# A change to a kernel

A Trainium2 kernel in raw Bass. Each change is traced through the code before it is run; then its result is given, and at the end why.

## The inputs

From the reference program:

~~~python
kernel_name = 'mk_decoder_preln_d1_seqx_r4_887ef1'
~~~

The reference program's inputs, by name, type and shape:

~~~text
x: float32 [8, 112, 512]
ctx_512: float32 [8, 375, 128]
L0_attn_Wq: float32 [512, 512]
L0_attn_Wk: float32 [128, 512]
L0_attn_Wv: float32 [128, 512]
L0_attn_Wp: float32 [512, 512]
L0_xattn_Wq: float32 [2048, 512]
L0_xattn_w_kc_q: float32 [16, 128, 384]
L0_xattn_w_kc_kv: float32 [16, 128, 128]
L0_xattn_W_qr: float32 [16, 384, 64]
L0_xattn_W_kr: float32 [16, 128, 64]
L0_xattn_Wo: float32 [512, 2048]
L0_ffn_gate: float32 [8, 512]
L0_ffn_expert_bias: float32 [8]
L0_ffn_w1: float32 [8, 256, 512]
L0_ffn_w2: float32 [8, 512, 256]
L0_ffn_w3: float32 [8, 256, 512]
L0_ffn_shared_w1: float32 [256, 512]
L0_ffn_shared_w2: float32 [512, 256]
L0_ffn_shared_w3: float32 [256, 512]
~~~

## The kernel

This version passes the check below. Parts that the changes do not touch are left out, as marked.

~~~python
from contextlib import ExitStack
from dataclasses import dataclass
import concourse.bass as bass
from concourse import mybir
F32 = mybir.dt.float32
F32R = mybir.dt.float32r
BF16 = mybir.dt.bfloat16
F16 = mybir.dt.float16
I32 = mybir.dt.int32
U32 = mybir.dt.uint32
ALU = mybir.AluOpType
ACT = mybir.ActivationFunctionType
X = mybir.AxisListType.X
B, T, C = 8, 112, 512
# ... lines 15 to 21 left out
L, LC = 375, 3
LP = L // LC
# ... lines 24 to 26 left out
HALF = B // 2
# ... lines 28 to 34 left out
ROW = C + 32
# ... lines 36 to 41 left out
def wait(eng, sem, value):
    if not (isinstance(value, int) and value <= 0):
        eng.wait_ge(sem, value)
# ... lines 45 to 48 left out
class Chain:
    def __init__(self, eng, sem):
        self.eng, self.sem, self.base, self.n = eng, sem, 0, 0
    def loop(self, base):
        self.base, self.n = base, 0
    def link(self, ins):
        self.n += 1
        ins.then_inc(self.sem, 1)
        self.eng.wait_ge(self.sem, self.base + self.n)
# ... lines 58 to 69 left out
def norm_scales(eng, own, norm, bs, steps=rsqrt_steps):
# ... lines 71 to 80 left out
def rsqrt(dve, link, var, y, t, y_i, var_i, steps=rsqrt_steps):
# ... lines 82 to 109 left out
def pick(dve, own, r, bias):
# ... lines 111 to 115 left out
    dve.wait_ge(own.sem, own.base + own.n)
# ... lines 117 to 119 left out
    dve.wait_ge(own.sem, own.base + own.n)
def mark(dve, own, r, iota, both_ready):
# ... lines 122 to 126 left out
    dve.wait_ge(own.sem, own.base + own.n)
# ... lines 128 to 159 left out
def build(nc, a, out):
    with ExitStack() as keep:
# ... lines 162 to 166 left out
        x_all = sb("x_all", [128, B, C])
        x_sb = x_all[0:T, :, :]
# ... lines 169 to 180 left out
        kept.update((name, sb(name, [T, EXPERTS])) for name in ("first", "limit", "jump"))
        kept.update(fxn_ready=sem("fxn_ready"), ends=sb("ends", [1, 2, EXPERTS]), shift=sb("shift_a", *ROUTE_SHAPES["weight"]))
# ... lines 183 to 187 left out
        kvn_dram = nc.dram_tensor("kvn_dram", (B, LP, LC, XD), F32).ap()
        kvt_dram = nc.dram_tensor("kvt_dram", (B, 128, 2, LE), F32).ap()
        aw_dram = nc.dram_tensor("aw_dram", (PAIRS, 128, C), F32).ap()
        slots_dram = nc.dram_tensor("slots_dram", (BLOCKS * 128, ROW), BF16).ap()
# ... lines 192 to 196 left out
        dve_chain = sem("dve_chain")
# ... lines 198 to 200 left out
        with ExitStack() as ctx:
            w13, w2, rows_a, spent = attention(nc, a, sem, sb, ctx, ident, x_all, x_sb, xn2_hl, w_raw, p_raw, mask, stats_all, ow_dram, kvn_dram, kvt_dram, aw_dram,
                      sw_raw, sw_hl, sd_raw, sd_hl, dve_chain, chain_end, slots_dram, done_dram, w13_dram, w2_dram, w_cast, rows_laid,
                      norm, small, kept, both_ready, rows_ready, s_ps, gu_done, norm0_ready, w_loaded)
        sb("shared_room", [128, 6 * KC * HID])
        experts(nc, a, sem, sb, ident, x_sb, xn2_hl, sw_hl, sd_hl, stats_all, dve_chain, chain_end, slots_dram, done_dram, w13_dram, w2_dram,
                w_cast, xg_late, norm, small, kept, both_ready, rows_ready, rows_a, s_ps, gu_done, norm0_ready, w_loaded, w13, w2, spent, out)
def attention(nc, a, sem, sb, ctx, ident, x_all, x_sb, xn2_hl, w_raw, p_raw, mask, stats_all, ow_dram, kvn_dram, kvt_dram, aw_dram,
              sw_raw, sw_hl, sd_raw, sd_hl, dve_chain, chain_end, slots_dram, done_dram, w13_dram, w2_dram, w_cast, rows_laid,
# ... lines 210 to 216 left out
    OT = 8 * T
    TILES = OT // 128
    ATILES = 4
    SLOTS = 9
    PSCALE = 2.0 ** 15
    PIECE = 128 - T
    OWN = T - (HALF - 1) * PIECE
# ... lines 224 to 227 left out
    def tile(name, shape, dt=F32):
        return sb(name, shape, dt, ctx)
# ... lines 230 to 240 left out
    with ExitStack() as room:
# ... lines 242 to 245 left out
        ctx_raw, kvn_sb = pairs("ctx_raw", [LP, LC, XD], F32, room), pairs("kvn_sb", [LP, LC, XD], F32, room)
        kcos, ksin, rot_t = (sb(name, [LP, LC, XD], F32, room) for name in ("kcos", "ksin", "rot_t"))
        kvn_sq, kvt_hl = sb("kvn_sq", [LP, 2, LC, XD], F32, room), sb("kvt_hl", [128, 2, LE], F32R, room)
# ... lines 249 to 260 left out
    qt_hl = tile("qt_hl", [128, 2, HALF, OT], F32R)
# ... lines 262 to 268 left out
    def context_tiles(s):
        kvr.append(tile(f"kvr{s}", [LP, LC * XD]))
        kvn.append(tile(f"kvn{s}", [LP, 2, LC * XD], F16))
# ... lines 272 to 285 left out
    ow.update((p, tile(f"ow{p}", [128, 2, 2, C], F16)) for p in (4, 5))
    with ExitStack() as room:
        sb("rows_gap", [128, ROWS_AT], BF16, room)
# ... lines 289 to 295 stand in the diff
    context_tiles(3)
    kvt.append(tile("kvt3", [128, 2, LE], F32R))
    xprob.update((z, tile(f"xprob{z}", [128, LE])) for z in range(7, SLOTS))
# ... lines 299 to 318 left out
    scale, rest, orest = tile("scale", [128, B + 1]), tile("rest", [128, B + 1]), tile("orest", [128, B])
    back, edge = tile("back", [128, B]), tile("edge", [128, 2])
    nmax, esum, erec = tile("nmax", [128, SLOTS]), tile("esum", [128, SLOTS]), tile("erec", [128, SLOTS])
    f_ps = [ctx.enter_context(nc.psum_tensor(f"f_ps{z}", [128, 512], F32)) for z in range(2)]
    b_ps = [ctx.enter_context(nc.psum_tensor(f"k_ps{z}", [128, 512], F32)) for z in range(2)]
    turn_ps = (f_ps[0][:, :], f_ps[1][:, :], s_ps[:, 3])
    c_ps, o_ps = b_ps
# ... lines 326 to 359 left out
    def cols(bank, rows=128):
        return bank[0:rows, 0:HT].rearrange("p (k t) -> p k t", k=KC)
# ... lines 362 to 370 left out
    xpv_done, xc_high, xc_low = sem("xpv_done"), sem("xc_high"), sem("xc_low")
    out_done, x_added = sem("xout_done"), sem("x_added")
# ... lines 373 to 404 left out
    def gives(m):
        return m % HALF == 0 and m < HALF * SHARED_TURNS
    def takes(m):
        return m % HALF > 0 and 0 <= m < HALF * SHARED_TURNS
# ... lines 409 to 414 stand in the diff
        return HALF * (n // (HALF * OCTS)) + n % HALF + 1
    def use(n, name):
        return sum(len(ring(m)) for m in range(n)) + ring(n).index(name)
# ... lines 418 to 421 left out
    def turned_cols(part):
        return slice(0, ATILES * 128) if part == "A" else slice(ATILES * 128, OT)
# ... lines 424 to 429 left out
    def batch(n):
        return HALF * (n // (HALF * OCTS)) + n % HALF
    with nc.Block() as block:
        @block.sync
        def _(sp):
# ... lines 435 to 460 left out
            def lent(half, z):
                b = HALF * half
                return x_all[OWN + z * PIECE:OWN + (z + 1) * PIECE, b, :], x_all[T:128, b + z + 1, :]
            def lend_tokens(half):
                for z in range(HALF - 1):
# ... lines 466 to 472 stand in the diff
            load_x(0)
            sp.dma_start(ident[:, :], a["ident"]).then_inc(const_loaded, 16)
# ... lines 475 to 536 left out
            for u in range(TURNS):
# ... lines 538 to 553 left out
                if u == 1:
                    sp.wait_ge(blank_ready, 2)
                    rows = slots_dram.rearrange("(j p) c -> p j c", p=128)
                    sp.dma_start(rows[:, :, 0:C], blank[:, :].bitcast(BF16).unsqueeze(1).broadcast_to([128, BLOCKS, C])).then_inc(rows_laid, 16)
                    sp.dma_start(rows[:, :, C:ROW].bitcast(I32), spare[:, :, :]).then_inc(rows_laid, 16)
# ... lines 559 to 580 left out
        def _(pe):
# ... lines 582 to 585 left out
            def scores_weight(p):
                pe.wait_ge(raw_m_loaded, 16 * p + 16)
                wait(pe, s_shifted, p)
# ... lines 589 to 612 left out
            def turn_context(b):
                pe.wait_ge(rot_done, b + 1)
                pe.wait_ge(b_copied, 2 * b + 1)
                for c in range(LC):
                    mm = pe.transpose(s_ps[:, 1, c * LP:(c + 1) * LP], kvn_sb[b % 2][:, c, :], ident[0:LP, 0:LP])
                mm.then_inc(kt_done, 1)
            def turn_x(i, q):
                pe.wait_ge(xn_ready, 2 * i + q + 1)
                wait(pe, qkt_copied, 4 * i)
# ... lines 622 to 667 left out
            def turn_probs(i, q):
                c = 2 * (i - 1) + q
                pe.wait_ge(p_ready, c + 1)
                if q == 0:
                    wait(pe, x2_low, c)
# ... lines 673 to 720 left out
            def x_take(n, name):
                wait(pe, emptied, use(n, name) - 2)
# ... lines 723 to 746 left out
            def x_scores(n, k):
# ... lines 748 to 753 left out
                wait(pe, xexp_done, g - 2)
                if (n, k) == (0, 1):
                    pe.wait_ge(scaled, 1)
                rows = slice(k * 128, (k + 1) * 128)
                mm3(pe, s_bank(n, k)[:, 0:LE], (qt_hl[:, 0, s, rows], qt_hl[:, 1, s, rows]),
# ... lines 759 to 767 left out
                    mm = pe.transpose(bank[0:LP, j * 128:(j + 1) * 128], xprob[slot(n - 1, k)][:, c * LP:(c + 1) * LP],
                                      ident[:, :])
                mm.then_inc(filled, 1)
# ... lines 771 to 777 stand in the diff
                    pe.wait_ge(kvn_low, kvn_count(n - 1))
                kv = kvn[(n - 1) % HALF]
                tok = slice(q * HT, (q + 1) * HT)
                for c in range(LC):
                    pe.wait_ge(emptied, use(n, f"{'AB'[q]}{c}") + 1)
                    mm = mm3(pe, c_ps[:, 0:HT], (kv[:, 0, c * XD:(c + 1) * XD], kv[:, 1, c * XD:(c + 1) * XD]),
                             (pt_hl[:, c, 0, tok], pt_hl[:, c, 1, tok]), start=(c == 0), stop=(c == LC - 1))
                mm.then_inc(xpv_done, 1)
            def x_project(m, i):
                if m < 0:
                    return
                q = i // 2
# ... lines 790 to 798 stand in the diff
                if gives(m):
                    mm = head_pair(p, q, i, m in (0, HALF))
                else:
                    for j in range(2):
# ... lines 803 to 805 left out
                        mm = mm3(pe, o_ps[0:rows, :], (ctx_hl[q][:, 0, h, 0:rows], ctx_hl[q][:, 1, h, 0:rows]),
                                 (ow[p][:, 0, j, :], ow[p][:, 1, j, :]), start=(i == 0 and j == 0), stop=(i == 3 and j == 1))
                mm.then_inc(out_done, 1)
            def head_pair(p, q, i, fresh):
                if p >= EARLY and fresh:
                    pe.wait_ge(ow_late, low_count(p, 1))
                for w, (x, y) in enumerate(((0, 0), (0, 1), (1, 0))):
                    for j in range(2):
                        mm = pe.matmul(o_ps[j * OWN:(j + 1) * OWN, :], ctx_hl[q][:, x, 2 * (i % 2) + j, 0:OWN], ow[p][:, y, j, :],
# ... lines 815 to 1014 left out
        def _(act):
            def x_high(i, q):
                act.wait_ge(xt_done, 2 * i + q + 1)
                act.copy(xt_hl[q][:, 0], cols(f_ps[q])).then_inc(xt_high, 1)
            def copy_v(i, q):
                b = 2 * i + q
                act.wait_ge(qkv_done, 2 * b + 2)
                wait(act, pv_done, b - 3)
                act.copy(v_sb[b % 4][:, :, :],
                         f_ps[1][0:T, 128:256].rearrange("p (g d) -> p g d", g=GROUPS)).then_inc(v_copied, 1)
            def copy_qk(i, q):
                for bank, dst in ((0, qt), (1, kt)):
                    act.wait_ge(qkt_done, 2 * (2 * i + q) + bank + 1)
                    wait(act, s_done, 2 * i + q)
                    act.copy(dst[:, :, :], cols(f_ps[bank])).then_inc(qkt_copied, 1)
            def exp(i, q):
                act.wait_ge(s_shifted, 2 * i + q + 1)
                act.activation(prob[q][:, :, :, :], prob[q][:, :, :, :], ACT.Exp, scale=SCALE).then_inc(s_exp, 1)
            def copy_probs(i, q):
                c = 2 * (i - 1) + q
                wait(act, pv_done, c)
                for j in range(PER):
                    act.wait_ge(pt_done, 4 * c + j + 1)
                    act.copy(probt[:, j],
                             b_ps[(j + q) % 2][0:T, 0:HT].rearrange("p (g t) -> p g t", g=GROUPS)).then_inc(pt_copied, 1)
            def heads_high(i, q):
                act.wait_ge(pv_done, 2 * (i - 1) + q + 1)
                act.copy(ot_hl[q][:, 0], cols(b_ps[q])).then_inc(ot_high, 1)
            def x2_part_high(i, q):
                c = 2 * (i - 1) + q
                act.wait_ge(x2t_done, c + 1)
                act.copy(x2_part(0, c), cols(b_ps[q])).then_inc(x2_high, 1)
            def copy_scores_weight(p):
                act.wait_ge(mt_done, p + 1)
                wait(act, tm_done, p)
                act.copy(mt_sb[:, :], s_ps[:, 0, 0:XK]).then_inc(mt_copied, 1)
            def copy_out_weight(p, i):
                if i == 0:
                    wait(act, b_stored, 16 * p)
                    wait(act, osq_done, p)
                act.wait_ge(b_done, 2 * p + i + 1)
                act.copy(bw_sb[:, i, :], s_ps[:, 1 + i, :]).then_inc(b_copied, 1)
            def copy_turned_scores_weight(p):
                act.wait_ge(tm_done, p + 1)
                act.copy(m_sb[:, :], s_ps[:, 0, 128:256]).then_inc(m_copied, 1)
            def copy_turned_query_weight(p):
                act.wait_ge(ta_done, p + 1)
                wait(act, a_stored, 16 * p)
                act.copy(aw_sb[:, :], s_ps[:, 0, :]).then_inc(a_ready, 1)
            def copy_query_weight(p):
                act.wait_ge(at_done, p + 1)
                wait(act, ta_done, p)
                act.copy(at_sb[:, :], s_ps[:, 3, :]).then_inc(at_copied, 1)
# ... lines 1068 to 1075 left out
            def context_turned_high(b):
                act.wait_ge(kt_done, b + 1)
                wait(act, kvt_stored, 16 * b)
                act.copy(kvt_hl[:, 0, 0:L], s_ps[:, 1, 0:L]).then_inc(kvt_high, 1)
            def high(n, name, dst, src):
                act.wait_ge(filled, use(n, name) + 1)
                act.copy(dst, src).then_inc(high_copied, 1)
# ... lines 1083 to 1095 left out
            def x_probs_high(n, part, c):
                if n:
                    name = f"{part}{c}"
                    act.wait_ge(filled, use(n, name) + 1)
                    act.activation(pt_hl[:, c, 0, turned_cols(part)], bank_of(n, name)[0:LP, 0:width(part)], ACT.Copy,
                                   scale=PSCALE).then_inc(high_copied, 1)
            def x_context_high(n, q):
                if n:
# ... lines 1104 to 1115 stand in the diff
                act.activation(xprob[z][:, 0:L], s_bank(n, k)[:, 0:L], ACT.Exp, bias=nmax[:, z:z + 1],
                               accum_out=esum[:, z:z + 1]).then_inc(xexp_done, 1)
            def x_query_weights_high(u, i):
                if u < TURNS:
                    act.wait_ge(qw_loaded[i], 32 * u + 32)
                    act.copy(qw[:, i, 0, :], qw_raw[:, i, 1, :]).then_inc(qw_high, 1)
# ... lines 1122 to 1124 left out
            def out_weights_high(p):
                if p < EARLY:
                    act.wait_ge(ow_scaled, p + 1)
                    act.copy(ow[p][:, 0], ow_raw[p % 2][:, :, :]).then_inc(ow_high, 1)
                else:
                    act.wait_ge(ow_loaded[p % 2], 16 * (p // 2) + 16)
                    act.activation(ow[p][:, 0], ow_raw[p % 2][:, :, :], ACT.Copy, scale=scale[:, B:B + 1]).then_inc(ow_high, 1)
            def context_split_high(n):
                half, s, m = n // (HALF * OCTS), n % HALF, batch(n)
# ... lines 1134 to 1139 left out
                act.activation(kvn[s][:, 0, :], kvr[s][:, :], ACT.Copy, scale=scale[0:LP, m:m + 1]).then_inc(kvn_high, 1)
            def shared_high(part):
                act.wait_ge(sw_loaded if part else sd_loaded, 16)
                act.copy(SHARED[part][1], SHARED[part][0]).then_inc(sh_high, 1)
            def tokens_high(b):
# ... lines 1145 to 1147 left out
                act.copy(xt0[:, :, :], cols(bank_of(n, name)))
                act.copy(x2_part(0, b), cols(bank_of(n, name))).then_inc(high_copied, 1)
            def second_high(b):
                name = f"X{b}"
                act.wait_ge(filled, use(AT[name], name) + 1)
                act.copy(x2_part(0, b), cols(bank_of(AT[name], name))).then_inc(high_copied, 1)
            def score_exp(b):
# ... lines 1155 to 1157 left out
                act.activation(bank[0:T, EXPERTS:2 * EXPERTS], bank[0:T, 0:EXPERTS], ACT.Exp, scale=-1.0).then_inc(high_copied, 1)
            def lay_first_rows():
                act.wait_ge(both_ready, 2)
                for b in range(HALF):
                    for r in range(IN_ATTENTION[b]):
                        act.activation(rows_a[:, b, r, 0:C], x_sb[:, b, :], ACT.Identity, bias=kept["shift"][:, r, b:b + 1],
                                       scale=kept["weight"][:, r, b:b + 1]).then_inc(rows_ready, 1)
# ... lines 1165 to 1204 left out
            def later_step(n):
# ... lines 1206 to 1212 left out
                x_probs_high(n, "B", 0)
                exps(n, 3)
                if s >= 2:
# ... lines 1216 to 1221 stand in the diff
                weights_high(HIGH_AFTER, n, "B1")
                exps(n, 5)
# ... lines 1224 to 1234 left out
            def last_step(n):
                for c in range(LC):
# ... lines 1237 to 1244 left out
            for k in range(KC):
                if k % 2 == 0:
                    act.wait_ge(wqkv_loaded[k // 2], 16)
                act.copy(wqkv_hl[:, 0, k, :], w_raw[:, k, :]).then_inc(wqkv_high, 1)
# ... lines 1249 to 1251 left out
            for i in range(ROUNDS):
# ... lines 1253 to 1301 left out
                if i == 0:
                    act.wait_ge(wp_loaded, 16)
                    act.copy(wp_hl[:, 0], p_raw[:, :, :]).then_inc(wp_high, 1)
# ... lines 1305 to 1336 left out
        def _(dve):
            own = Chain(dve, dve_chain)
            def layernorm(b0, dst, ready):
                dve.wait_ge(x1_added, b0 + 2)
                for q in range(2):
                    dve.bn_stats(stats[:, q, :], x_sb[:, b0 + q, :]).then_inc(dve_chain, 1)
                own.n += 2
                dve.wait_ge(dve_chain, own.base + own.n)
                for q in range(2):
                    dve.bn_aggr(var[:, q, :], stats[:, q, :]).then_inc(dve_chain, 1)
                own.n += 2
                dve.wait_ge(dve_chain, own.base + own.n)
                own.link(dve.tensor_copy(vv[:, :], var[:, :, 1]))
                rsqrt(dve, own.link, vv[:, :], rstd[:, :], newt[:, :], rstd[:, :].bitcast(I32), vv[:, :].bitcast(I32))
                wait(dve, x2t_done, b0)
                for q in range(2):
                    dve.tensor_scalar(dst[q][:, :], x_sb[:, b0 + q, :], var[:, q, 0:1], rstd[:, q:q + 1],
                                      ALU.subtract, ALU.mult).then_inc(ready, 1)
            def first_stats(b0, b1):
                for b in range(b0, b1):
                    if b % 2 == 0:
                        dve.wait_ge(x_loaded[b // 2], 16)
                    dve.bn_stats(stats_all[:, b, :], x_sb[:, b, :]).then_inc(dve_chain, 1)
                    own.n += 1
                dve.wait_ge(dve_chain, own.n)
                aggregate(dve, stats_all, first, slice(b0, b1), aggregated)
            def first_norm(i):
                wait(dve, xt_done, 2 * i)
                wait(dve, norm0_ready, min(i, 2))
                for q in range(2):
                    b = 2 * i + q
                    dve.tensor_scalar(xn[q][:, :], x_sb[:, b, :], mean1[:, b, 0:1], rstd1[:, b:b + 1],
                                      ALU.subtract, ALU.mult).then_inc(xn_ready, 1)
            def x_low(i, q):
                dve.wait_ge(xt_high, 2 * i + q + 1)
                dve.tensor_tensor(xt_hl[q][:, 1], cols(f_ps[q]), xt_hl[q][:, 0], ALU.subtract).then_inc(xt_low, 1)
            def rope(i, q):
                b = 2 * i + q
                for n, (h, t1, t2) in enumerate((
# ... lines 1376 to 1378 left out
                    if n == 0:
                        dve.wait_ge(qkv_done, 2 * b + 1)
                        wait(dve, qkt_done, 2 * (b - 1))
# ... lines 1382 to 1390 left out
            def shift(i, q):
# ... lines 1392 to 1395 left out
                wait(dve, pt_done, 4 * (b - 1))
                dve.tensor_tensor(prob[q][:, :, :, :], s4, top[:, :, :].unsqueeze(3).broadcast_to([T, PER, GROUPS, T]),
                                  ALU.subtract).then_inc(s_shifted, 1)
# ... lines 1399 to 1402 left out
            def heads_low(i, q):
                dve.wait_ge(ot_high, 2 * (i - 1) + q + 1)
                dve.tensor_tensor(ot_hl[q][:, 1], cols(b_ps[q]), ot_hl[q][:, 0], ALU.subtract).then_inc(ot_low, 1)
            def add(i, q):
                c = 2 * (i - 1) + q
                dve.wait_ge(pj_done, c + 1)
                dve.tensor_tensor(x_sb[:, c, :], x_sb[:, c, :], b_ps[q][0:T, :], ALU.add).then_inc(x1_added, 1)
            def x2_part_low(i, q):
                c = 2 * (i - 1) + q
                dve.wait_ge(x2_high, c + 1)
                dve.tensor_tensor(x2_part(1, c), cols(b_ps[q]), x2_part(0, c), ALU.subtract).then_inc(x2_low, 1)
            def copy_scores_weight(p):
                dve.wait_ge(tm_done, p + 1)
                wait(dve, at_done, p)
                dve.tensor_copy(m_sb[:, :], s_ps[:, 0, 128:256]).then_inc(m_copied, 1)
            def copy_query_weight(p):
                dve.wait_ge(ta_done, p + 1)
                wait(dve, a_stored, 16 * p)
                dve.tensor_copy(aw_sb[:, :], s_ps[:, 0, :]).then_inc(a_ready, 1)
            def context_turned_low(b):
                dve.wait_ge(kvt_high, b + 1)
                wait(dve, kvt_stored, 16 * b)
                dve.tensor_tensor(kvt_hl[:, 1, 0:L], s_ps[:, 1, 0:L], kvt_hl[:, 0, 0:L], ALU.subtract).then_inc(kvt_low, 1)
            def find_scales():
                dve.wait_ge(summed, 1)
                bank = s_ps[:, 1, 0:B + PAIRS]
                dve.tensor_copy(bound[:, 0:B], bank[:, 0:B]).then_inc(dve_chain, 1)
                dve.tensor_reduce(bound[:, B:B + 1], bank[:, B:B + PAIRS], X, ALU.max).then_inc(dve_chain, 1)
                own.n += 2
                dve.wait_ge(dve_chain, own.base + own.n)
                half = bound[:, :].bitcast(I32)
                own.link(dve.tensor_scalar(half, half, 24, None, ALU.logical_shift_right))
                dve.tensor_scalar(scale[:, :].bitcast(I32), half, float(-(1 << 23)), float(204 << 23), ALU.mult, ALU.add).then_inc(dve_chain, 1)
                dve.tensor_scalar(rest[:, :].bitcast(I32), half, float(1 << 23), float(50 << 23), ALU.mult, ALU.add).then_inc(dve_chain, 1)
                own.n += 2
                dve.wait_ge(dve_chain, own.base + own.n)
                dve.tensor_scalar(orest[:, :], rest[:, 0:B], rest[:, B:B + 1], None, ALU.mult).then_inc(scaled, 1)
            def context_split_low(n):
                s, m = n % HALF, batch(n)
# ... lines 1442 to 1444 left out
                dve.scalar_tensor_tensor(kvn[s][:, 1, :], kvr[s][:, :], scale[0:LP, m:m + 1], kvn[s][:, 0, :],
                                         ALU.mult, ALU.subtract).then_inc(kvn_low, 1)
            def low(n, name, dst, src, hi):
                dve.wait_ge(high_copied, use(n, name) + 1)
                dve.tensor_tensor(dst, src, hi, ALU.subtract).then_inc(emptied, 1)
# ... lines 1450 to 1457 left out
            def probs_low(n, part, c):
                if n:
                    name, tok = f"{part}{c}", turned_cols(part)
                    dve.wait_ge(high_copied, use(n, name) + 1)
                    dve.scalar_tensor_tensor(pt_hl[:, c, 1, tok], bank_of(n, name)[0:LP, 0:width(part)], PSCALE, pt_hl[:, c, 0, tok],
# ... lines 1463 to 1476 stand in the diff
                dve.tensor_reduce(nmax[:, z:z + 1], s_bank(n, k)[:, 0:L], X, ALU.max, negate=True).then_inc(xmax_done, 1)
            def recips(n, k):
# ... lines 1479 to 1481 left out
            def weights_low(n, place):
                for p, j in LOW_BEFORE.get((n, place), ()):
                    dve.wait_ge(ow_high, p + 1)
                    dve.scalar_tensor_tensor(ow[p][:, 1, j], ow_raw[p % 2][:, j, :], scale[:, B:B + 1], ow[p][:, 0, j],
                                             ALU.mult, ALU.subtract).then_inc(ow_late, 1)
            def x_add(m):
                if m < 0:
                    return
                dve.wait_ge(out_done, 4 * m + 4)
                b, add = batch(m), dve.scalar_tensor_tensor
                if m == 1:
# ... lines 1493 to 1506 stand in the diff
                first_of = orest.rearrange("p (h s) -> p h s", s=HALF)[:, :, 0:1]
                own.link(dve.scalar_tensor_tensor(by_half, first_of.broadcast_to([128, B // HALF, HALF]), edge[:, 1:2], by_half,
                                                  ALU.mult, ALU.add))
            def edges():
                dve.wait_ge(const_loaded, 16)
                dve.tensor_reduce(edge[:, 0:1], ident[:, 0:T], X, ALU.add).then_inc(dve_chain, 1)
                dve.tensor_reduce(edge[:, 1:2], ident[:, T:128], X, ALU.add).then_inc(dve_chain, 1)
                own.n += 2
# ... lines 1515 to 1521 stand in the diff
                name = f"T{b - 1}"
                if b:
# ... lines 1524 to 1527 left out
                dve.tensor_scalar(xn0[:, :], x_sb[:, b, :], norm[0][:, b, 0:1], norm[1][:, b:b + 1],
                                  ALU.subtract, ALU.mult).then_inc(xn0_ready, 1)
            def second_stats():
                for b in (B - 2, B - 1):
                    dve.bn_stats(stats_all[:, b, :], x_sb[:, b, :]).then_inc(dve_chain, 1)
                own.n += 2
                dve.wait_ge(dve_chain, own.base + own.n)
                aggregate(dve, stats_all, norm, slice(B - 2, B), aggregated)
            def second_normal(b):
# ... lines 1537 to 1540 left out
                dve.tensor_scalar(xn0[:, :], x_sb[:, b, :], norm[0][:, b, 0:1], norm[1][:, b:b + 1],
                                  ALU.subtract, ALU.mult).then_inc(xn0_ready, 1)
            def tokens_low(b, kind="T"):
                name = f"{kind}{b}"
                dve.wait_ge(high_copied, use(AT[name], name) + 1)
                dve.tensor_tensor(x2_part(1, b), cols(bank_of(AT[name], name)), x2_part(0, b), ALU.subtract).then_inc(emptied, 1)
# ... lines 1547 to 1553 left out
                dve.tensor_scalar(route.total[:, :], bank_of(AT["C"], "C")[0:T, n:n + EXPERTS], 127.0, None, ALU.add).then_inc(emptied, 1)
            def route_part(names):
                for name in names:
                    if name == "C":
                        round_counts()
                    elif name[0] in "TX":
                        tokens_low(int(name[1]), name[0])
# ... lines 1561 to 1568 stand in the diff
                    tokens_normal(0)
                if n == ROUTED + 5:
                    tokens_normal(2)
            def late_part(n):
                if n == 1:
                    second_stats()
                if n == 3:
# ... lines 1576 to 1581 stand in the diff
                    aggregate(dve, stats_all, norm, FIRST_HALF, aggregated)
                if n == ROUTED + 2:
                    dve.wait_ge(rows_laid, 16 * 6)
# ... lines 1585 to 1590 left out
            def start_step(n):
# ... lines 1592 to 1599 left out
                x_add(n - 2)
# ... lines 1601 to 1627 left out
            def later_step(n):
# ... lines 1629 to 1640 left out
                maxes(n, 4)
                recips(n, 3)
                early_part(n)
# ... lines 1644 to 1656 stand in the diff
                recips(n, 6)
                late_part(n)
                weights_low(n, "end")
                x_context_low(n, 1)
                route_part(BEHIND.get(n, ()))
            def last_step(n):
                for c in range(LC):
                    probs_low(n, "A", c)
                probs_low(n, "B", 0)
                x_add(n - 2)
# ... lines 1667 to 1670 left out
                dve.wait_ge(dve_chain, own.base + own.n)
# ... lines 1672 to 1685 left out
                x_add(n - 1)
                norm_stats(n - 1)
                dve.wait_ge(norm0_ready, 5)
                for b in range(HALF, B - 1):
                    dve.tensor_scalar(kept["fxn"][:, b - HALF, :], x_sb[:, b, :], norm[0][:, b, 0:1], norm[1][:, b:b + 1],
                                      ALU.subtract, ALU.mult).then_inc(kept["fxn_ready"], 1)
# ... lines 1692 to 1698 left out
            for k in range(KC):
                dve.wait_ge(wqkv_high, k + 1)
                dve.tensor_tensor(wqkv_hl[:, 1, k, :], w_raw[:, k, :], wqkv_hl[:, 0, k, :],
                                  ALU.subtract).then_inc(wqkv_low, 1)
# ... lines 1703 to 1760 left out
            x_heads_low(0, 1)
            heads_low(ROUNDS, 1)
# ... lines 1763 to 1768 stand in the diff
            maxes(0, 2)
            recips(0, 1)
            x_heads_low(0, 3)
# ... lines 1772 to 1785 left out
            dve.wait_ge(dve_chain, own.base + own.n)
            chain_end[0] = own.base + own.n
        @block.gpsimd
        def _(pool):
            own = Chain(pool, rot_chain)
            def rope_context(b):
# ... lines 1792 to 1794 left out
                wait(pool, kt_done, b - 1)
                wait(pool, rot_done, b)
                wait(pool, ksq_done, b - 1)
                wait(pool, kvn_stored[b % 2], 16 * (b // 2))
# ... lines 1799 to 1825 left out
            def query_weights_low(u, i):
                if u < TURNS:
                    pool.wait_ge(qw_high, qw_count(u, i))
                    pool.tensor_tensor(qw[:, i, 1, :], qw_raw[:, i, 1, :], qw[:, i, 0, :],
                                       ALU.subtract).then_inc(qw_low, 1)
            def scale_out_weights(p):
# ... lines 1832 to 1835 left out
                pool.tensor_tensor(raw, raw, scale[:, B:B + 1].broadcast_to([128, 2 * C]), ALU.mult).then_inc(ow_scaled, 1)
            def out_weights_low(p):
                pool.wait_ge(ow_high, p + 1)
                pool.tensor_tensor(ow[p][:, 1], ow_raw[p % 2][:, :, :], ow[p][:, 0], ALU.subtract).then_inc(ow_low, 1)
# ... lines 1840 to 1846 stand in the diff
                pool.wait_ge(sh_high, part + 1)
                raw, high, low = SHARED[part]
                pool.tensor_tensor(low, raw, high, ALU.subtract).then_inc(sh_low, 1)
            def lay_blank():
                pool.wait_ge(pj_done, B)
                pool.memset(blank[:, :], 0.0).then_inc(blank_ready, 1)
                pool.iota(spare[:, :, :], [[128, BLOCKS], [0, (ROW - C) // 2]], base=HALVES * SPARE, channel_multiplier=1).then_inc(blank_ready, 1)
                own.link(pool.iota(token[:, :, :, :], [[SPARE, HALVES], [1, TOP2], [TOP2 * T, HALF]], base=0, channel_multiplier=TOP2))
# ... lines 1855 to 1860 left out
            def first_half_ends():
# ... lines 1862 to 1868 left out
                own.link(pool.tensor_tensor(jump[:, :], jump[:, :], limit[:, :], ALU.subtract))
# ... lines 1870 to 1880 left out
            for i in range(ROUNDS):
# ... lines 1882 to 1894 left out
                if i == 0:
                    pool.wait_ge(wp_high, 1)
                    pool.tensor_tensor(wp_hl[:, 1], p_raw[:, :, :], wp_hl[:, 0], ALU.subtract).then_inc(wp_low, 1)
# ... lines 1898 to 1945 left out
def experts(nc, a, sem, sb, ident, x_sb, xt_hl, sw_hl, sd_hl, stats_all, dve_chain, chain_end, slots_dram, done_dram, w13_dram, w2_dram,
# ... lines 1947 to 1955 left out
    with ExitStack() as ctx:
        def tile(name, shape, dt=F32):
            return sb(name, shape, dt, ctx)
# ... lines 1959 to 1984 left out
        rows = tile("rows", [T, B, TOP2, ROW], BF16)
# ... lines 1986 to 1989 left out
        ps = [s_ps[:, z] for z in range(4)] + [ctx.enter_context(nc.psum_tensor(f"e_ps{z}", [128, 512], F32))[:, :] for z in range(4, 8)]
# ... lines 1991 to 1993 left out
        b_ps, h_ps, o_ps = ps[4:6], ps[6], ps[2:4]
# ... lines 1995 to 2012 left out
        def put_by(g):
            return [sum(1 for k in range(g) if k % SENT == z) for z in range(SENT)]
# ... lines 2015 to 2023 left out
        with nc.Block() as block:
            @block.sync
            def _(sp):
                def turn_slots(i):
                    z, j0, j1 = TURNS[i]
                    wait(sp, xg_loaded, 16 * i)
# ... lines 2030 to 2042 left out
                for stored, base in y_stored:
                    sp.wait_ge(stored, base + 16 * HALF)
            @block.gpsimd
            def _(pool):
# ... lines 2047 to 2054 left out
                late = rows[:, HALF:B, :, :].rearrange("t b r c -> t (b r) c").bitcast(I32)
# ... lines 2056 to 2060 left out
                for b in range(HALF, B):
                    for r in range(TOP2):
                        pool.wait_ge(slot_ready, 1 + TOP2 * (b - HALF) + r + 1)
                        send(b, r, rows[:, b, r, :])
                pool.wait_ge(hs_low, UNITS)
                every = hs[:, 1, :].bitcast(I32)
                pool.iota(every, [[1, N]], base=0, channel_multiplier=0).then_inc(tokens_laid, 1)
# ... lines 2068 to 2075 left out
            def _(pe):
# ... lines 2077 to 2114 left out
                def up(g, e):
# ... lines 2116 to 2121 left out
                    wait(pe, hid_done, g - 1)
# ... lines 2123 to 2125 left out
                def turn_hidden(g):
# ... lines 2127 to 2129 left out
                    wait(pe, hid_copied, g)
# ... lines 2131 to 2134 left out
                def down(g, e):
# ... lines 2136 to 2138 left out
                    wait(pe, o_copied, g - 1)
                    for m in range(HC):
                        mm = pe.matmul(o_ps[g % 2][:, :], hid_t[g % 2][:, m, :], w2[:, e, m, :], start=(m == 0), stop=(m == HC - 1))
# ... lines 2142 to 2162 left out
                def gather(b):
                    loaded, base = got_loaded[b]
                    pe.wait_ge(loaded, base + 16)
# ... lines 2166 to 2207 left out
            def _(act):
                def copy_tokens(s):
# ... lines 2210 to 2212 left out
                    act.copy(xt[:, :, s * T:(s + 1) * T], src).then_inc(t_copied, 1)
                    act.copy(xt_hl[:, 0, :, b * T:(b + 1) * T], src).then_inc(t_high, 1)
                def lay_row(b, r):
                    act.activation(rows_a[:, b, r, 0:C], x_sb[:, b, :], ACT.Identity, bias=kept["shift"][:, r, b:b + 1],
                                   scale=kept["weight"][:, r, b:b + 1]).then_inc(rows_ready, 1)
                def score_exp():
                    act.wait_ge(gate_done, 1)
                    act.activation(route.score[:, :, :], g_ps[0:T, 0:HALF * EXPERTS].rearrange("p (b e) -> p b e", b=HALF), ACT.Exp,
                                   scale=-1.0).then_inc(gate_exp, 1)
                def shared_silu(u):
                    act.wait_ge(gu_done, u + 1)
                    wait(act, h_done, u - 1)
                    act.activation(act_sb[u % 2][:, :], gu_ps[u][0][:, 0:HT], ACT.Silu).then_inc(silu_done, 1)
                def shared_high(u):
                    half, m = u // HC, u % HC
                    act.wait_ge(h_done, u + 1)
                    act.copy(hs_hl[:, 0, m, half * HT:(half + 1) * HT], hs[:, m, half * HT:(half + 1) * HT]).then_inc(hs_high, 1)
                def up_act(g):
                    act.wait_ge(up_done, g + 1)
                    wait(act, hid_done, g - 1)
                    act.activation(up_sb[g % 2][:, :], b_ps[g % 2][:, 0:HID], ACT.Silu).then_inc(up_silu, 1)
                def copy_hidden(g):
                    act.wait_ge(hid_turned, g + 1)
                    wait(act, o_done, g - 1)
                    act.copy(hid_t[g % 2][:, :, :],
# ... lines 2238 to 2257 left out
            def _(dve):
                own = Chain(dve, dve_chain)
                own.loop(chain_end[0])
                def normalise(b):
                    dve.tensor_scalar(xn[:, b - HALF, :], x_sb[:, b, :], mean[:, b, 0:1], rstd[:, b:b + 1],
                                      ALU.subtract, ALU.mult).then_inc(xn_ready, 1)
                def tokens_low(s):
# ... lines 2265 to 2267 left out
                    dve.tensor_tensor(xt_hl[:, 1, :, late], xt[:, :, tok], xt_hl[:, 0, :, late], ALU.subtract).then_inc(t_low, 1)
# ... lines 2269 to 2289 left out
                def owners():
                    n_f, start, last = route.n_f, route.start, ends[0:1, 0, EXPERTS - 1:EXPERTS]
                    own.link(dve.tensor_tensor(n_f[0:1, :], n_f[0:1, :], start[0:1, :], ALU.add))
                    own.link(dve.scalar_tensor_tensor(ends[:, 1, :], n_f[0:1, :], last, ends[:, 0, :], ALU.add, ALU.subtract))
# ... lines 2294 to 2306 left out
                def lay_rows(b):
                    s = b - HALF
                    for r in range(TOP2):
                        dve.tensor_scalar(rows[:, b, r, 0:C], xn[:, s, :], route.weight[:, r, s:s + 1], None,
# ... lines 2311 to 2316 left out
                def shared_hidden_low(u):
# ... lines 2318 to 2320 left out
                    dve.tensor_tensor(hs_hl[:, 1, m, tok], hs[:, m, tok], hs_hl[:, 0, m, tok], ALU.subtract).then_inc(hs_low, 1)
                def hidden(g):
                    dve.wait_ge(up_silu, g + 1)
                    wait(dve, hid_turned, g - 1)
                    dve.tensor_tensor(hid[g % 2][:, :], b_ps[g % 2][:, HID:2 * HID], up_sb[g % 2][:, :], ALU.mult).then_inc(hid_done, 1)
                def copy_out(g):
# ... lines 2327 to 2330 left out
                    dve.tensor_copy(o_sb[z][:, :], o_ps[g % 2][:, :]).then_inc(o_copied, 1)
# ... lines 2332 to 2346 left out
                aggregate(dve, stats_all, norm, last, dve_chain)
                own.n += 1
                dve.wait_ge(dve_chain, own.base + own.n)
# ... lines 2350 to 2385 left out
def kernel(**inputs):
# ... lines 2387 to 2391 left out
    def rows(w):
# ... lines 2393 to 2410 left out
    kcos = np.cos(xang).reshape(LC, LP, XD).transpose(1, 0, 2)
    ksin = (np.sin(xang) * sign).reshape(LC, LP, XD).transpose(1, 0, 2)
# ... lines 2413 to 2440 left out
~~~

## The check

Each version is built for the chip and then run in the instruction-level simulator with its race detector on. The run must end, and the outputs must be finite and agree with the reference within bounds. A version can fail by a data race, a semaphore race, a deadlock, NaN or inf, wrong values, a read of memory that it has not written, or a refusal by the build. The simulator fills memory that was never written with NaN and refuses most reads of bytes that still belong to an earlier tile. The race detector takes semaphore waits and drains, with what follows from them, as order. Queue order serves between TensorE's matmuls and transposes, except in the row-tile case below; on another engine it does not order a compute instruction's write after an earlier compute instruction's read, whatever the distance. It also counts as data races, when nothing orders them, two engines on one PSUM bank and 32-partition quadrant, reads included; two matmuls from different row tiles of one tiling mode into one bank and quadrant; and two Pool instructions in which different Q7 cores both read or both write the same 16 partitions, the cores being counted from each operand's start partition. A wait on an engine's compute instruction covers its earlier compute instructions. Most reads of SBUF or PSUM bytes last written under another tensor's name are refused, padding included.

## Change 1, to the kernel above

~~~diff
--- before.py
+++ after.py
@@ -289,7 +289,8 @@
         rows_a = sb("rows_a", [T, HALF, TOP2, ROW], BF16, room)
     ow.update((p, tile(f"ow{p}", [128, 2, 2, C], F16)) for p in (6, 7))
     pt_hl = tile("pt_hl", [LP, LC, 2, OT], F16)
-    tile("pt_rest", [128, LC * OT - 2 * 2 * C])
+    side = tile("side", [128, C])
+    tile("pt_rest", [128, LC * OT - 2 * 2 * C - C])
     ctx_hl = pairs("ctx_hl", [128, 2, 4, 128], F16)
     given = tile("given", [128, 2, 2, 4, T - OWN], F16)
     tile("ctx_rest", [128, 384])
@@ -409,6 +410,12 @@
     LAID = [mq for n in range(1, STEPS) for mq in ((n - 2, 1), (n - 1, 0)) if takes(mq[0])]
     def laid_count(m, q):
         return LAID.index((m, q)) + 1
+    def own_count(m, q):
+        return 2 * m + q + 1 + sum(2 for b in range(m) if gives(b)) + (q if gives(m) else 0)
+    def given_count(m, q):
+        return own_count(m, q) + 1
+    def added_count(m):
+        return m + 1 + sum(1 for b in range(m + 1) if gives(b))
     def given_of(x, q):
         return given[:, q, x]
     def kvn_count(n):
@@ -466,7 +473,7 @@
                     home, away = lent(half, z)
                     sp.dma_start(away, home).then_inc(x_moved, 16)
             def return_tokens(half, m):
-                sp.wait_ge(x_added, m + 1)
+                sp.wait_ge(x_added, added_count(m))
                 for z in range(HALF - 1):
                     home, away = lent(half, z)
                     sp.dma_start(home, away).then_inc(x_moved, 16)
@@ -771,7 +778,7 @@
             def gather(n, q):
                 if n == 0:
                     return
-                wait(pe, xc_low, 2 * (n - 1) + q)
+                wait(pe, xc_low, own_count(n - 1, q) - 1)
                 if n == 1 and q == 0:
                     pe.wait_ge(x1_added, B)
                 if q == 0:
@@ -790,9 +797,9 @@
                 p = pair_of(m, i)
                 if p < EARLY and m == 0:
                     pe.wait_ge(ow_low, p + 1)
-                pe.wait_ge(xc_low, 2 * m + q + 1)
-                if i == 0:
-                    wait(pe, x_added, m)
+                pe.wait_ge(xc_low, own_count(m, q))
+                if i == 0 and m:
+                    pe.wait_ge(x_added, added_count(m - 1))
                 if takes(m) and i % 2 == 0:
                     pe.wait_ge(pieces_laid, laid_count(m, q))
                 rows = 128 if takes(m) else T
@@ -1104,12 +1111,15 @@
                     act.wait_ge(xpv_done, 2 * (n - 1) + q + 1)
                     m, heads = n - 1, c_ps[:, 0:HT].rearrange("p (h t) -> p h t", h=4)
                     own_t = OWN if gives(m) else T
+                    act.activation(ctx_hl[q][:, 0, :, 0:own_t], heads[:, :, 0:own_t], ACT.Copy, scale=1.0 / PSCALE).then_inc(xc_high, 1)
                     if gives(m):
                         if m:
                             act.wait_ge(pieces_laid, laid_count(m - 1, q))
-                        act.activation(given_of(0, q), heads[:, :, OWN:T], ACT.Copy,
-                                       scale=1.0 / PSCALE)
-                    act.activation(ctx_hl[q][:, 0, :, 0:own_t], heads[:, :, 0:own_t], ACT.Copy, scale=1.0 / PSCALE).then_inc(xc_high, 1)
+                        act.activation(given_of(0, q), heads[:, :, OWN:T], ACT.Copy, scale=1.0 / PSCALE).then_inc(xc_high, 1)
+            def side_copy(m):
+                if m >= 0 and gives(m):
+                    act.wait_ge(out_done, 4 * m + 4)
+                    act.copy(side[0:OWN, :], o_ps[OWN:2 * OWN, :]).then_inc(x_added, 1)
             def exps(n, k):
                 z = slot(n, k)
                 act.wait_ge(xmax_done, TILES * n + k + 1)
@@ -1216,6 +1226,7 @@
                     x_query_weights_high(u + 1, 2 * (s - 2))
                 exps(n, 4)
                 x_context_high(n, 0)
+                side_copy(n - 2)
                 context_split_high(n)
                 route_part(INSIDE.get(n, ()))
                 x_probs_high(n, "B", 1)
@@ -1463,14 +1474,15 @@
                                              ALU.mult, ALU.subtract).then_inc(emptied, 1)
             def x_context_low(n, q):
                 if n:
-                    dve.wait_ge(xc_high, 2 * (n - 1) + q + 1)
+                    dve.wait_ge(xc_high, own_count(n - 1, q))
                     m, heads = n - 1, c_ps[:, 0:HT].rearrange("p (h t) -> p h t", h=4)
                     own_t = OWN if gives(m) else T
-                    if gives(m):
-                        dve.scalar_tensor_tensor(given_of(1, q), heads[:, :, OWN:T],
-                                                 1.0 / PSCALE, given_of(0, q), ALU.mult, ALU.subtract)
                     dve.scalar_tensor_tensor(ctx_hl[q][:, 1, :, 0:own_t], heads[:, :, 0:own_t], 1.0 / PSCALE, ctx_hl[q][:, 0, :, 0:own_t],
                                              ALU.mult, ALU.subtract).then_inc(xc_low, 1)
+                    if gives(m):
+                        dve.wait_ge(xc_high, given_count(m, q))
+                        dve.scalar_tensor_tensor(given_of(1, q), heads[:, :, OWN:T], 1.0 / PSCALE, given_of(0, q),
+                                                 ALU.mult, ALU.subtract).then_inc(xc_low, 1)
             def maxes(n, k):
                 z = slot(n, k)
                 dve.wait_ge(xs_done, TILES * n + k + 1)
@@ -1493,14 +1505,18 @@
                     dve.wait_ge(x_moved, 16 * 2 * (HALF - 1))
                 if m == HALF * SHARED_TURNS:
                     dve.wait_ge(x_moved, 16 * 4 * (HALF - 1))
-                if gives(m):
-                    xb = x_all[0:OWN, b, :]
-                    own.link(add(xb, o_ps[0:OWN, :], back[0:OWN, b:b + 1], xb, ALU.mult, ALU.add))
-                    add(xb, o_ps[OWN:2 * OWN, :], back[0:OWN, b:b + 1], xb, ALU.mult, ALU.add).then_inc(x_added, 1)
-                else:
-                    rows = 128 if takes(m) else T
-                    xb = x_all[0:rows, b, :]
-                    add(xb, o_ps[0:rows, :], back[0:rows, b:b + 1], xb, ALU.mult, ALU.add).then_inc(x_added, 1)
+                if m % HALF == 0 and m:
+                    dve.wait_ge(dve_chain, own.base + own.n)
+                rows = OWN if gives(m) else 128 if takes(m) else T
+                xb = x_all[0:rows, b, :]
+                add(xb, o_ps[0:rows, :], back[0:rows, b:b + 1], xb, ALU.mult, ALU.add).then_inc(x_added, 1)
+            def side_add(m):
+                if m >= 0 and gives(m):
+                    b = batch(m)
+                    dve.wait_ge(x_added, added_count(m))
+                    dve.scalar_tensor_tensor(x_all[0:OWN, b, :], side[0:OWN, :], back[0:OWN, b:b + 1], x_all[0:OWN, b, :],
+                                             ALU.mult, ALU.add).then_inc(dve_chain, 1)
+                    own.n += 1
             def lent_scales():
                 own.link(dve.tensor_scalar(back[:, :], orest[:, :], edge[:, 0:1], None, ALU.mult))
                 by_half = back.rearrange("p (h s) -> p h s", s=HALF)
@@ -1515,7 +1531,7 @@
                 dve.wait_ge(dve_chain, own.base + own.n)
             def norm_stats(m):
                 if m >= 0 and m // HALF % OCTS == OCTS - 1 and not gives(m):
-                    dve.wait_ge(x_added, m + 1)
+                    dve.wait_ge(x_added, added_count(m))
                     dve.bn_stats(stats_all[:, batch(m), :], x_sb[:, batch(m), :]).then_inc(dve_chain, 1)
                     own.n += 1
             def tokens_normal(b):
@@ -1561,8 +1577,6 @@
                     else:
                         score_one(int(name[1]))
             def early_part(n):
-                if n == 1:
-                    lent_scales()
                 if n == 3:
                     second_normal(B - 2)
                 if n == ROUTED + 3:
@@ -1576,6 +1590,7 @@
                     second_normal(B - 1)
                 if n == ROUTED + 1:
                     dve.wait_ge(x_moved, 16 * 3 * (HALF - 1))
+                    dve.wait_ge(dve_chain, own.base + own.n)
                     dve.bn_stats(stats_all[:, 0, :], x_sb[:, 0, :]).then_inc(dve_chain, 1)
                     own.n += 1
                     dve.wait_ge(dve_chain, own.base + own.n)
@@ -1644,13 +1659,14 @@
                 weights_low(n, "context")
                 x_context_low(n, 0)
                 recips(n, 4)
+                x_add(n - 2)
                 context_split_low(n)
-                x_add(n - 2)
                 route_part(INSIDE.get(n, ()))
                 probs_low(n, "B", 1)
                 maxes(n, 5)
                 norm_stats(n - 2)
                 weights_low(n, "B2")
+                side_add(n - 2)
                 probs_low(n, "B", 2)
                 maxes(n, 6)
                 recips(n, 5)
@@ -1763,6 +1779,7 @@
             maxes(0, 0)
             recips(0, 0)
             pair_low(0, 3)
+            lent_scales()
             add(ROUNDS, 1)
             x_heads_low(0, 2)
             maxes(0, 1)
@@ -1840,7 +1857,7 @@
             def lay_pieces(m, q):
                 if takes(m):
                     z = m % HALF - 1
-                    pool.wait_ge(xc_low, 2 * (m - z - 1) + q + 1)
+                    pool.wait_ge(xc_low, given_count(m - z - 1, q))
                     pool.wait_ge(out_done, 4 * (m - 1) + 2 * q + 2)
                     pool.tensor_copy(ctx_hl[q][:, :, :, T:128], given[:, q, :, :, z * PIECE:(z + 1) * PIECE]).then_inc(pieces_laid, 1)
             def shared_low(part):
~~~

### Trace

1. Hunks in order.
- New SBUF tile `side` [128, C] fp32, and `pt_rest` shrinks by C.
- New counters `own_count`, `given_count`, `added_count`.
- `return_tokens` waits on `x_added` at `added_count(m)`.
- `gather` waits on `xc_low` at `own_count(n-1,q) - 1`.
- `x_project` waits on `xc_low` at `own_count(m,q)` and on `x_added` at `added_count(m-1)`.
- `x_context_high`: the `ctx_hl` copy comes first and the `given` copy second, each incrementing `xc_high`. New `side_copy` reads `o_ps[OWN:2*OWN]` on ScalarE and increments `x_added`.
- `side_copy(n-2)` is called in ScalarE's `later_step`.
- `x_context_low`: own part first, `given` part second, each incrementing `xc_low`.
- `x_add` does one add per m, with a new `dve_chain` wait. New `side_add` adds `side` into `x_all` and increments `dve_chain`.
- `norm_stats` waits at `added_count(m)`.
- `lent_scales` leaves `early_part`.
- `late_part` gains a `dve_chain` wait.
- `x_add` moves before `context_split_low`, and `side_add` is called.
- `lent_scales` is placed after `pair_low(0, 3)`.
- `lay_pieces` waits at `given_count`.

2. Numbers. T=112, PIECE=16, HALF=4, OWN=112-48=64, OT=896. `pt_rest` was 2688-2048=640 columns and becomes 128, plus 512 for `side`, so the space is unchanged. `gives(m)` holds at m=0, 4, and so on, below HALF*SHARED_TURNS.

3. Do the `xc_high` and `xc_low` counts match the increments? For m=0 the order is own q0, given q0, own q1, given q1, values 1, 2, 3, 4. `own_count(0,0)`=1, `given_count(0,0)`=2, `own_count(0,1)`=0+1+1+0+1=3, `given_count(0,1)`=4. For m=1: 2+0+1+2=5, then 6. For m=4, when it gives: 8+1+2=11, which follows 4+2·3=10 earlier increments. Each semaphore has one incrementing engine. The counts agree.

4. `gather(n,q)` overwrites `c_ps` after `xc_low >= own_count-1`. For (m=0,q=1) that is 2, the `given` low read of q0, the last reader. For (1,0) it is 4. ScalarE's reads are covered, since the VectorE `given` read waited `xc_high >= given_count`. The write-after-read on `c_ps` holds.

5. Do two engines read `c_ps` at once? Before the change ScalarE did both reads and then incremented once, so VectorE began only after both. Now, for m=0, q=0:
- ScalarE: `act.activation(ctx_hl[q][:, 0, :, 0:own_t], heads[:, :, 0:own_t], ...).then_inc(xc_high, 1)` gives 1.
- ScalarE next: `act.activation(given_of(0, q), heads[:, :, OWN:T], ...)`, reading `c_ps` on all 128 partitions. With m=0 the `pieces_laid` wait is skipped.
- VectorE: `dve.wait_ge(xc_high, own_count(n - 1, q))` passes at 1, then it reads `heads[:, :, 0:own_t]`, the same bank `k_ps0`, all 128 partitions.
The wait on `given_count` comes only after that VectorE read. ScalarE's second read waits on nothing that follows VectorE's own-part read, which has not been signalled to ScalarE. The two reads are unordered, in one bank and all four quadrants. The Trainium skill's page "PSUM — Partial Sum Buffer" states that any two engines on one bank and quadrant collide, ScalarE read against VectorE read included, and at disjoint columns too. The check counts this as a data race.

6. Could an earlier VectorE wait already order its read after ScalarE's `given` copy? The printed neighbours before `x_context_low(n, 0)` are `maxes(n, 4)`, `recips(n, 3)`, `early_part(n)`, `weights_low(n, "context")`. On ScalarE, `x_context_high(n, 0)` follows `exps(n, 4)`. `recips(n, 3)` can at most follow `exps(n, 3)` by its index; its body is left out. `recips(n, 4)` comes after the read. `weights_low` waits on `ow_high`, for the entries `LOW_BEFORE` lists, and that table is left out. For q=1 VectorE passes `recips(n, 6)`, `late_part`, `weights_low(n, "end")`; ScalarE's place for `x_context_high(n, 1)` is left out. No printed line orders the pair. It arises at n=1 (m=0), and again at every giving m.

7. `side_copy` against `x_add` on `o_ps`. ScalarE reads partitions 64 to 127 and VectorE reads partitions 0 to 63 (`rows = OWN`). These are quadrants 2–3 against 0–1 of bank `k_ps1`, which the same page records as running clean. Both wait `out_done >= 4m+4`, the last matmul of the group. The split at 64 closes this.

8. Can different increments meet a wait on `x_added`, now raised by two engines? For m=0 both raise it, and `added_count(0)`=2. Waits at 2: `x_project(1, 0)`, `side_add(0)`, `return_tokens` if called with 0. Value 2 needs both, because `x_add(1)` waits `out_done >= 8`, which needs `x_project(1,0)`, which waits for 2. `added_count(1)`=3, `added_count(3)`=5, `added_count(4)`=7 when m=4 gives. The value 6 is ambiguous, and no printed wait uses it. The waits land on unambiguous values.

9. `side` writer and reader. ScalarE writes `side[0:64]` before its increment, and `side_add` reads the same rows after `x_added >= added_count(m)`, which also covers `x_add`'s write of `x_all[0:64, b]`. The next `side_copy(4)` waits `out_done >= 20`. That follows `x_project(4,0)`, which waits `added_count(3)`, raised by `x_add(3)`, a later VectorE instruction than `side_add(0)`; a wait on it covers the earlier read. Both SBUF inputs of `side_add` start at partition 0. `side` takes bytes formerly in `pt_rest`, which may overlay earlier tiles; those lifetimes are in left-out lines. `side_copy` is called only in `later_step`, and whether every giving m=n-2 falls in a `later_step` rather than `start_step` or `last_step` is left out. If it fell in `start_step`, the count would stall, at n=2 or later.

10. Readers of `side_add`'s result. `x_add` at m=4 and `late_part` gain `dve.wait_ge(dve_chain, own.base + own.n)`. `own.n += 1` keeps the chain count right. `lend_tokens` and `return_tokens` move rows OWN to T of the giver, outside rows 0 to 63. The removed `own.link` carried one chain wait, now replaced by the `x_added` wait.

11. Deadlock from the ScalarE reorder: `side_copy(n-2)` waits for `x_project(n-2, 3)`, which needs, among others, `xc_low` of step n-1 and, for n above 2, `added_count(n-3)`, both earlier. TensorE's order is left out, so no cycle shows in print. The `pieces_laid` wait now sits after the first increment, which only loosens it. `lent_scales` reads `orest` and `edge`; whether `find_scales` and `edges` precede its new place, and with what wait, is left out. That place lies in step 0.

12. Ranking. The `c_ps` conflict of step 5 rests on printed lines, is unordered on every schedule, and arises at n=1, before `side_copy(0)` at n=2. The `lent_scales` move could fail earlier but no printed line shows it. The forecast is a data race: a ScalarE read and a VectorE read of bank `k_ps0` on the same quadrants.

Verdict before the run: it fails with a data race (chance of passing: 6 in 100).

### Result

The version failed with a data race.

~~~text
PsumBankConflict: PSUM bank conflict (core 0): DVE READ(k_ps0) and the earlier Activation READ(k_ps0) both use PSUM bank 6, partitions 0-31, and nothing orders them: the earlier instruction is Activation instruction #195 and engine DVE is only synchronized with Activation instructions through #194.
Prior Instruction I-4341 : ACT Activation out=[dt.float16@given_set:[[768, 128], [1, 192]]] in=[dt.float32@k_ps0_set+64:[[512, 128], [112, 4], [1, 48]], 0, 0.000030517578125, 0] func=ActivationFunctionType.Copy  update:S[xc_high]++1
Current Instruction I-5507 : DVE TensorScalarPtr wait:S[xc_high]>=1 out=[dt.float16@ctx_hl0_set+512:[[1024, 128], [128, 4], [1, 64]]] in=[dt.float32@k_ps0_set:[[512, 128], [112, 4], [1, 64]], 0.000030517578125, dt.float16@ctx_hl0_set:[[1024, 128], [128, 4], [1, 64]]] op0=AluOpType.mult reverse0=False op1=AluOpType.subtract reverse1=False apply_transpose=False is_tensor_scalar_addr=False is_scalar_tensor_tensor=True is_tensor_tensor_scan=False negate_second_output=False  update:S[xc_low]++1
~~~

## Trying a fix

Step 5 found this fault: I-4341 is ScalarE's `given` copy, I-5507 VectorE's own-part read passing at `xc_high` 1, both in `k_ps0`, bank 6. VectorE's first read must await `given_count`. Step 11's open `lent_scales` move likewise gets an explicit `scaled` wait for `orest`.

~~~diff
--- before.py
+++ after.py
@@ -1475,5 +1475,5 @@
             def x_context_low(n, q):
                 if n:
-                    dve.wait_ge(xc_high, own_count(n - 1, q))
+                    dve.wait_ge(xc_high, given_count(n - 1, q) if gives(n - 1) else own_count(n - 1, q))
                     m, heads = n - 1, c_ps[:, 0:HT].rearrange("p (h t) -> p h t", h=4)
                     own_t = OWN if gives(m) else T
@@ -1481,5 +1481,4 @@
                                              ALU.mult, ALU.subtract).then_inc(xc_low, 1)
                     if gives(m):
-                        dve.wait_ge(xc_high, given_count(m, q))
                         dve.scalar_tensor_tensor(given_of(1, q), heads[:, :, OWN:T], 1.0 / PSCALE, given_of(0, q),
                                                  ALU.mult, ALU.subtract).then_inc(xc_low, 1)
@@ -1519,4 +1518,5 @@
                     own.n += 1
             def lent_scales():
+                dve.wait_ge(scaled, 1)
                 own.link(dve.tensor_scalar(back[:, :], orest[:, :], edge[:, 0:1], None, ALU.mult))
                 by_half = back.rearrange("p (h s) -> p h s", s=HALF)
~~~

At m=0 VectorE now waits for `xc_high` 2 and 4, so both ScalarE reads of `c_ps` end before its own; the own part still comes first on each engine and no count changes. The `scaled` wait needs `find_scales` to stand earlier in VectorE's queue, which the data requires anyway. The main risks left are the bytes under `side` and the early `lent_scales`, whose neighbouring lines are left out. Chance of passing: 77 in 100.

The patched version passed the check.

The run confirms that waiting for `given_count` closes the reported conflict; the patched version was not run on a chip. The patch cures it and gives up the overlap of VectorE's own-part read with ScalarE's `given` read. "Must" overstates: the `given` copy could instead wait on `xc_low` at `own_count(m, q)`, which would order the two reads the other way; no run tested this, and whether it could deadlock for `q` = 1 depends on left-out lines. The `scaled` wait guesses at left-out lines.

## Why change 1 failed

The rule is the checker's, and the Trainium skill's page "PSUM — Partial Sum Buffer" states it too: two engines on one bank and quadrant collide, two reads included. Before the change, one increment, on the later of ScalarE's two copies, covered both reads. A chip would be harmed when the reads overlap: that page reports a collision error and mostly wrong data for the readers (not run on a chip).

The trace in hindsight. Step 5 decided it. The counts of steps 2, 3, 4 and 8 recompute as written.

Step 6 rested on left-out lines (`recips`, `LOW_BEFORE`); the message settles it for `q` = 0 at `m` = 0, since VectorE was synchronized only through #194, and says nothing of `q` = 1 or of later giving `m`. Steps 9 and 11 also rested on left-out lines: the bytes under `side`, the step holding `side_copy`, the new place of `lent_scales`, and a possible cycle. The patched version keeps the first two and ScalarE's order unchanged, which settles them for the check, as it does the quadrant split of step 7. It keeps the place of `lent_scales` too, but with a `scaled` wait added, so its pass shows that `find_scales` comes early enough. The trace named no second fault, and the run showed none.

To carry over. When one increment after several reads of a PSUM bank is split into one per read, check that each of those reads is still ordered, before or after, against every access of another engine to that bank and quadrant, even where the columns are disjoint and both engines only read.
